# Preparation of the last group's weights done per sample pair, with its own semaphores and a reordered tail on all engines

A Trainium2 kernel in raw Bass, reviewed for correctness before it was run.

## The reference

~~~python
import numpy as np
import jax
import jax.numpy as jnp
def _softmax(x, axis=-1):
    return jax.nn.softmax(x, axis=axis)
def _gelu(x):
    return jax.nn.gelu(x, approximate=True)
def _silu(x):
    return jax.nn.silu(x)
def _sigmoid(x):
    return jax.nn.sigmoid(x)
def _layernorm(x, axis=-1, eps=1e-05):
    m = jnp.mean(x, axis=axis, keepdims=True)
    v = jnp.var(x, axis=axis, keepdims=True)
    return (x - m) / jnp.sqrt(v + eps)
def _scatter_add(tgt, idx, src, axis=0):
    return tgt.at[idx].add(src)
def _segment_sum(src, seg, n):
    return jax.ops.segment_sum(src, seg, n)
kernel_name = 'mk_cond_resid_d1_seqx_r4_586c96'
def setup_inputs(seed: int=0):
    np.random.seed(seed)
    _w = jnp.asarray
    def _rec_inputs():
        import jax
        import jax.numpy as jnp
        _rk = jax.random.key(seed)
        x = -0.0003929 + 0.9999 * jax.random.normal(jax.random.fold_in(_rk, 1), (128, 64, 1024), jnp.float32)
        _lenS = 64 - jax.random.randint(jax.random.fold_in(_rk, 7), (128,), 0, max(1, 64 // 4) + 1, jnp.int32)
        _lenS2 = 64 - jax.random.randint(jax.random.fold_in(_rk, 8), (128,), 0, max(1, 64 // 4) + 1, jnp.int32)
        cond_512 = 0.00782532 + 1.00527 * jax.random.normal(jax.random.fold_in(_rk, 11), (128, 128), jnp.float32)
        return (x, cond_512)
    x, cond_512 = _rec_inputs()
    def _L0_cond_setup():
        import jax, jax.numpy as jnp
        from jax import lax
        import numpy as np
        CIN, COUT, K, STYLE_DIM = (64, 64, 3, 128)
        N_LAYERS = 4
        TYPES = ('same', 'upsample', 'same', 'downsample')
        SCALE = 1.0 / float(np.sqrt(CIN * K ** 2))
        EPS = 1e-08
        _BK = np.array([1.0, 3.0, 3.0, 1.0], dtype=np.float32)
        BLUR_K = _BK / _BK.sum()
        def _blur(x, kern, pad):
            B, C, _ = x.shape
            xp = jnp.pad(x, ((0, 0), (0, 0), (pad[0], pad[1])))
            w = jnp.broadcast_to(kern.astype(x.dtype)[None, None, :], (C, 1, kern.shape[0]))
            return lax.conv_general_dilated(xp, w, (1,), 'VALID', feature_group_count=C, dimension_numbers=('NCH', 'OIH', 'NCH'))
        def _conv_same(x, w):
            p = (K - 1) // 2
            return lax.conv_general_dilated(x[None], w, (1,), [(p, p)], dimension_numbers=('NCH', 'OIH', 'NCH'))[0]
        def _conv_down(x, w):
            return lax.conv_general_dilated(x[None], w, (2,), 'VALID', dimension_numbers=('NCH', 'OIH', 'NCH'))[0]
        def _conv_up(x, w_t):
            return lax.conv_transpose(x[None], w_t, (2,), 'VALID', dimension_numbers=('NCH', 'IOH', 'NCH'), transpose_kernel=True)[0]
        def _layer(x, style, w, b, mw, mb, typ):
            s = style @ mw.T + mb
            weight = SCALE * w * s[:, None, :, None]
            demod = lax.rsqrt(jnp.sum(weight * weight, axis=(2, 3)) + EPS)
            weight = weight * demod[:, :, None, None]
            blur_k = jnp.asarray(BLUR_K)
            if typ == 'same':
                out = jax.vmap(_conv_same)(x, weight) + b[None, :, None]
            elif typ == 'upsample':
                out = jax.vmap(_conv_up)(x, weight.transpose(0, 2, 1, 3)) + b[None, :, None]
                out = _blur(out, 2.0 * blur_k, (1, 1))
            elif typ == 'downsample':
                xb = _blur(x, blur_k, (2, 2))
                out = jax.vmap(_conv_down)(xb, weight) + b[None, :, None]
            else:
                raise NotImplementedError(typ)
            return out
        key = jax.random.key(seed)
        ks = jax.random.split(key, 6)
        B, L = (16, 1024)
        return {'x': jax.random.normal(ks[0], (B, CIN, L), dtype=jnp.float32), 'style': jax.random.normal(ks[1], (B, STYLE_DIM), dtype=jnp.float32), 'weights': jax.random.normal(ks[2], (N_LAYERS, COUT, CIN, K), dtype=jnp.float32), 'biases': jax.random.normal(ks[3], (N_LAYERS, COUT), dtype=jnp.float32) * 0.1, 'mod_w': jax.random.normal(ks[4], (N_LAYERS, CIN, STYLE_DIM), dtype=jnp.float32) / np.sqrt(STYLE_DIM), 'mod_b': 1.0 + 0.1 * jax.random.normal(ks[5], (N_LAYERS, CIN), dtype=jnp.float32)}
    _L0_cond_all = _L0_cond_setup()
    _L0_cond_in = {k: v for k, v in _L0_cond_all.items() if k in ('weights', 'biases', 'mod_w', 'mod_b')}
    del _L0_cond_all
    return {'x': x, 'cond_512': cond_512, 'L0_cond_weights': _L0_cond_in['weights'], 'L0_cond_biases': _L0_cond_in['biases'], 'L0_cond_mod_w': _L0_cond_in['mod_w'], 'L0_cond_mod_b': _L0_cond_in['mod_b']}
def reference(x, cond_512, L0_cond_weights, L0_cond_biases, L0_cond_mod_w, L0_cond_mod_b):
    import jax
    import jax.numpy as jnp
    def _L0_cond_ref(x, style, weights, biases, mod_w, mod_b):
        import jax, jax.numpy as jnp
        from jax import lax
        import numpy as np
        CIN, COUT, K, STYLE_DIM = (64, 64, 3, 128)
        N_LAYERS = 4
        TYPES = ('same', 'upsample', 'same', 'downsample')
        SCALE = 1.0 / float(np.sqrt(CIN * K ** 2))
        EPS = 1e-08
        _BK = np.array([1.0, 3.0, 3.0, 1.0], dtype=np.float32)
        BLUR_K = _BK / _BK.sum()
        def _blur(x, kern, pad):
            B, C, _ = x.shape
            xp = jnp.pad(x, ((0, 0), (0, 0), (pad[0], pad[1])))
            w = jnp.broadcast_to(kern.astype(x.dtype)[None, None, :], (C, 1, kern.shape[0]))
            return lax.conv_general_dilated(xp, w, (1,), 'VALID', feature_group_count=C, dimension_numbers=('NCH', 'OIH', 'NCH'))
        def _conv_same(x, w):
            p = (K - 1) // 2
            return lax.conv_general_dilated(x[None], w, (1,), [(p, p)], dimension_numbers=('NCH', 'OIH', 'NCH'))[0]
        def _conv_down(x, w):
            return lax.conv_general_dilated(x[None], w, (2,), 'VALID', dimension_numbers=('NCH', 'OIH', 'NCH'))[0]
        def _conv_up(x, w_t):
            return lax.conv_transpose(x[None], w_t, (2,), 'VALID', dimension_numbers=('NCH', 'IOH', 'NCH'), transpose_kernel=True)[0]
        def _layer(x, style, w, b, mw, mb, typ):
            s = style @ mw.T + mb
            weight = SCALE * w * s[:, None, :, None]
            demod = lax.rsqrt(jnp.sum(weight * weight, axis=(2, 3)) + EPS)
            weight = weight * demod[:, :, None, None]
            blur_k = jnp.asarray(BLUR_K)
            if typ == 'same':
                out = jax.vmap(_conv_same)(x, weight) + b[None, :, None]
            elif typ == 'upsample':
                out = jax.vmap(_conv_up)(x, weight.transpose(0, 2, 1, 3)) + b[None, :, None]
                out = _blur(out, 2.0 * blur_k, (1, 1))
            elif typ == 'downsample':
                xb = _blur(x, blur_k, (2, 2))
                out = jax.vmap(_conv_down)(xb, weight) + b[None, :, None]
            else:
                raise NotImplementedError(typ)
            return out
        out = x
        for i, typ in enumerate(TYPES):
            out = _layer(out, style, weights[i], biases[i], mod_w[i], mod_b[i], typ)
        return out
    x = x + _L0_cond_ref(x, cond_512, L0_cond_weights, L0_cond_biases, L0_cond_mod_w, L0_cond_mod_b)
    return x
_drawn_inputs = setup_inputs
def setup_inputs(seed=0):
    import zlib
    import numpy as np
    out = dict(_drawn_inputs(seed))
    spreads = {}
    factors = {}
    for name, (base, spread) in spreads.items():
        noise = np.random.default_rng([zlib.crc32(name.encode()), seed]).standard_normal(out[name].shape)
        drawn = base * np.exp(spread * noise) if base else spread * noise
        out[name] = jnp.asarray(drawn.astype(out[name].dtype))
    for name, factor in factors.items():
        out[name] = (out[name] * factor).astype(out[name].dtype)
    return out
~~~

## The kernel before

This version passed the check below.

Parts that the change does not touch are left out, as marked.

~~~python
from contextlib import ExitStack
import concourse.bass as bass
from concourse import mybir
ALU = mybir.AluOpType
ACT = mybir.ActivationFunctionType
F32 = mybir.dt.float32
F32R = mybir.dt.float32r
B = 128
C = 64
NG = 4
NGR = B // NG
NC = NG * C
Q = 2
NQ = B // Q
H = 256
XW = H + 2
EC = 32
XR = 3
XH = 3
TR = 2
YR = 2
NP = 4
NX = 9
JUNK = 20
EPS = 1e-8 * (C * 9)
PROLOGUE = [(0, 0), (0, 1), (0, 2), (0, 3), (0, 4), (0, 5), (0, 6), (1, 0), (1, 1)]
FIRST = [[(1, 2), (1, 3)], [(1, 4), (1, 5), (1, 6)], [(2, 0), (2, 1)], [(2, 2), (2, 3), (3, 0), (3, 1)]]
SLOTS = [[(1, 4), (1, 5), (1, 6)], [(2, 2)], [(2, 3)], [(3, 0), (3, 1)]]
S0, W0, W1, S2, W2, W3, W4 = range(7)
PARTS = [slice(S0, W1 + 1), slice(S2, W3 + 1)]
# ... lines 31 to 34 left out
ORDER = PROLOGUE + [x for b in range(B) for x in units_of(b)]
PLACE = {x: n for n, x in enumerate(ORDER)}
def build(nc, xin, xe, cw, a2, b1, q3, ed, wt2, wt, m2, m301, eye, out, oute):
    with ExitStack() as ctx:
        def sb(name, shape, dt=F32):
            return ctx.enter_context(nc.sbuf_tensor(name, shape, dt))
        def sem(name):
            return ctx.enter_context(nc.semaphore(name))
        X = sb("X", [128, XR, Q, 4, XW])
        xh = sb("xh", [128, XH, Q, 3, XW], F32R)
        xl = sb("xl", [128, XH, Q, 3, XW], F32R)
        T = sb("T", [128, TR, Q, 2, H])
        Wf = sb("Wf", [128, 2, 7, 128])
        W = sb("W", [128, 2, 7, 2, 2, 2, 128], F32R)
        M = sb("M", [128, 2, 2, 128], F32R)
# ... lines 50 to 56 left out
        ID = sb("ID", [128, 2, 128])
# ... lines 58 to 66 left out
        E = sb("E", [128, 4, 3, 128])
        MS = sb("MS", [128, 2 * 128 + 8])
        EYE = sb("EYE", [128, 128])
        S = sb("S", [128, 4, B])
        DD = sb("DD", [128, 4, B])
        RR = sb("RR", [128, 4, B])
# ... lines 73 to 82 left out
        XE = sb("XE", [128, B, 8])
        EP = sb("EP", [128, B, 3])
        ZE = sb("ZE", [128, EC, 7])
        Y = sb("Y", [128, EC, 12])
        U = sb("U", [128, EC, 10])
        HH = sb("HH", [128, EC, 10])
# ... lines 89 to 93 left out
        WT = Tw[0:64, 0:768].rearrange("p (l t m) -> p l t m", l=4, t=3)
        A2f = Tw[:, 768:1280]
        Cf = Tw[:, 1280:1792].rearrange("p (d m) -> p d m", d=4)
        SQ = X[0:64, XR - 1].rearrange("p q e k -> p (q e k)")[:, 0:1536].rearrange("p (l t m) -> p l t m", l=4, t=3)
        M301 = flat3(Wf, 0, 384)
        eyes = [EYE[:]] + [flat3(Wf, a, a + 128) for a in (384, 512, 640)]
        ST = MS[:, 128:256]
        BB = MS[:, 256:264].rearrange("p (k l) -> p k l", k=2)
        b1w = flat(b1s, 0, 4 * C).rearrange("p (s c) -> p s c", s=4)
        B1hw, B1lw = (t[:].rearrange("p a v b -> p (a v b)") for t in (B1h, B1l))
        XS = flat(b1s, 0, 8 * EC).rearrange("p (b n) -> p b n", n=8)
        XB = flat(b1s, 8 * EC, 15 * EC).rearrange("p (b n) -> p b n", n=7)
        Y2 = flat(RR, 0, 10 * EC).rearrange("p (b n) -> p b n", n=10)
        def psum(name):
            return ctx.enter_context(nc.psum_tensor(name, [128, 512], F32))
        pg = [psum(f"pg{i}") for i in range(NP)]
        pe_ = psum("pe")
        py = [psum(f"py{i}") for i in range(YR)]
        ps = psum("ps")
        pm = ps[:, 0:H]
        RP = pe_[:, 128:512].rearrange("p (l b) -> p l b", l=3)
        kp = pe_[0:64, 128:256]
        scales = {2: pg[3][:, 0:128], 3: pg[2][:, 0:128], 0: ps[:, 0:128], 1: ps[:, 128:256]}
        s_in = {n: sem("i_" + n) for n in ("m2", "m301", "wt2", "wt", "q3", "a2", "cw", "b1", "ed", "xe", "eye")}
        s_x = [sem(f"x{i}") for i in range(XR)]
        s_st = [sem(f"st{i}") for i in range(TR)]
        s_w = [sem("w0"), sem("w1")]
        s_w0, s_w1 = sem("w00"), sem("w01")
        s_h0, s_l0, s_sa = sem("h0"), sem("l0"), sem("sa")
        s_xh, s_xl = sem("xh"), sem("xl")
        s_s, s_cd = sem("s"), sem("cd")
        s_a, s_ae, s_p, s_y, s_eo = (sem(n) for n in ("a", "ae", "p", "y", "eo"))
        s_c, s_ce = sem("c"), sem("ce")
        s_q3f, s_q3h, s_q3l = sem("q3f"), sem("q3h"), sem("q3l")
        s_q2h, s_q2l, s_gh, s_gl, s_wh, s_wl = (sem(n) for n in ("q2h", "q2l", "gh", "gl", "wh", "wl"))
        s_id = sem("id")
        s_e, s_ed = sem("e"), sem("ed")
        s_a2, s_cl, s_b1d = sem("a2l"), sem("cl"), sem("b1d")
        s_pp, s_ch, s_eps, s_ms, s_sq, s_ss, s_rr, s_sc, s_k0, s_b1, s_j, s_ey, s_vh, s_vl, s_k = (
            sem(n) for n in ("pp", "ch", "eps", "ms", "sq", "ss", "rr", "sc", "k0", "b1", "j", "ey", "vh", "vl", "k"))
        PP_S2, PP_E2, PP_S3, PP_S01, PP_B1, PP_E01, PP_E3, PP_K1, PP_K2, PP_K3 = range(1, 11)
        SC_S3, SC_D32, SC_D21, SC_D, SC_K2, SC_K3, SC_CV = range(1, 8)
        K_A2, K_B1, K_C, K_K1 = 1, 2, 3, 4
        AT = {2: 0, 0: 1, 1: 2, 3: 3}
        L = {0: 0, 1: 1, 3: 2, 2: 3}
        r32 = lambda ap: ap.bitcast(F32)
        def bc(ap, n):
            return ap.unsqueeze(2).to_broadcast([ap.shape[0], ap.shape[1], n])
        def bc2(ap, n):
            return ap.rearrange("p (a b) -> p a b", a=2).unsqueeze(2).to_broadcast([ap.shape[0], 2, n * C, 2])
        def split_mm(eng, o, wh_, wl_, rh, rl, first, last, onto=False):
            eng.matmul(o, wh_, rh, start=first, stop=False, skip_group_check=onto)
            eng.matmul(o, wh_, rl, start=False, stop=False, skip_group_check=onto)
            return eng.matmul(o, wl_, rh, start=False, stop=last, skip_group_check=onto)
        def lone_mm(eng, o, wh_, wl_, r, first, last):
            eng.matmul(o, wh_, r, start=first, stop=False)
            return eng.matmul(o, wl_, r, start=False, stop=last)
        def lone_low(eng, h, f):
            return eng.tensor_tensor(h, f, r32(h), ALU.subtract)
        gs = lambda ap, g: ap[:, g * NG:(g + 1) * NG]
        bank = lambda ap, v: ap[:, 0:256 * v].rearrange("p (a v m) -> p a v m", a=2, v=v)
        cols = lambda ap: ap.rearrange("p a (m b) -> p a m b", b=2) if len(ap.shape) == 3 else ap.rearrange(
            "p a v (m b) -> p a (v m) b", b=2)
        cnt = lambda g, u: PLACE[g, u] + 1
        q3b = lambda: q3s[:].rearrange("p v o -> p (v o)").unsqueeze(2).to_broadcast([128, 2 * C, 2])
        q3d = lambda g, a: D32[:, g * NG + 2 * a:g * NG + 2 * a + 2].unsqueeze(1).to_broadcast([128, 2 * C, 2])
        taps_of = lambda g, t, k: W[:, g % 2, PARTS[k], t, :, 0].rearrange("p v a m -> p a v m")
        lo, hi = slice(0, 64), slice(64, 128)
        two = lambda ap: ap.rearrange("p (l b) -> p l b", l=2)
        crossed = lambda g: 16 * (NX * (g // 2 + 1) - (3 if g == NGR - 1 else 0))
        block = ctx.enter_context(nc.Block())
        @block.sync
        def _(sp):
            for n, dst, src in (("m2", MS[:], m2),
                                ("m301", M301, m301),
                                ("q3", q3s[:], q3.rearrange("p (k o) -> p k o", k=2)),
                                ("b1", b1w, b1.rearrange("p (s c) -> p s c", s=4)),
                                ("a2", A2f, a2)):
                sp.dma_start(dst, src).then_inc(s_in[n], 16)
            def load(n):
                if n == XR - 1:
                    sp.wait_ge(s_pp, PP_E3)
# ... lines 176 to 179 left out
            def store(n):
                sp.wait_ge(s_y, Q * (n + 1))
                sp.dma_start(out[n * Q:(n + 1) * Q].rearrange("b p e k -> p b e k"), T[:, n % TR]
                             ).then_inc(s_st[n % TR], 16)
            def cross(g, k):
                w = r32(W[:, g % 2])
                sp.wait_ge(s_wh, 3 * g + k + 1)
                sp.wait_ge(s_wl, 3 * g + k + 1)
                a = slice(0 if g else 1, 2)
                if k == 0:
                    sp.dma_start(w[hi, S0:W1 + 1, :, a, 1], w[lo, S0:W1 + 1, :, a, 0]).then_inc(s_w[g % 2], 16)
                    sp.dma_start(w[lo, S0, :, a, 1], w[hi, W0, :, a, 0]).then_inc(s_w[g % 2], 16)
                    sp.dma_start(w[lo, W1, :, a, 1], w[hi, W0, :, a, 0]).then_inc(s_w[g % 2], 16)
                elif k == 1:
                    sp.dma_start(w[hi, S2:W3 + 1, :, a, 1], w[lo, S2:W3 + 1, :, a, 0]).then_inc(s_w[g % 2], 16)
                    sp.dma_start(w[lo, W2, :, a, 1], w[hi, W1, :, a, 0]).then_inc(s_w[g % 2], 16)
                    sp.dma_start(w[lo, W3:W4 + 1, :, a, 1], w[hi, W2:W3 + 1, :, a, 0]).then_inc(s_w[g % 2], 16)
                else:
                    sp.dma_start(w[lo, W4, :, a, 0], r32(M[lo, :, a])).then_inc(s_w[g % 2], 16)
                    sp.dma_start(w[hi, W4, :, a, 1], r32(M[lo, :, a])).then_inc(s_w[g % 2], 16)
                    sp.dma_start(w[lo, S2, :, a, 1], r32(M[hi, :, a])).then_inc(s_w[g % 2], 16)
            load(0)
            for n, dst, src in (("cw", Cf, cw.rearrange("p (d m) -> p d m", d=4)),
                                ("ed", E[:], ed.rearrange("p (l t m) -> p l t m", l=4, t=3))):
                sp.dma_start(dst, src).then_inc(s_in[n], 16)
            sp.wait_ge(s_k0, K_B1)
            for p in (lo, hi):
                sp.dma_start(r32(B1dh[p, :]), r32(B1hw[lo, 2 * C:11 * C])).then_inc(s_b1d, 16)
            sp.wait_ge(s_b1, 1)
            for p in (lo, hi):
                sp.dma_start(r32(B1dl[p, :]), r32(B1lw[lo, 2 * C:11 * C])).then_inc(s_b1d, 16)
            load(1)
            load(2)
            sp.dma_start(XE[:], xe).then_inc(s_in["xe"], 16)
            w = r32(W[:, 0])
            sp.wait_ge(s_h0, 1)
            sp.wait_ge(s_l0, 1)
            sp.dma_start(w[hi, S0:W1 + 1, :, 0, 1], w[lo, S0:W1 + 1, :, 0, 0]).then_inc(s_w0, 16)
            sp.dma_start(w[lo, S0, :, 0, 1], w[hi, W0, :, 0, 0]).then_inc(s_w0, 16)
            sp.dma_start(w[lo, W1, :, 0, 1], w[hi, W0, :, 0, 0]).then_inc(s_w1, 16)
            for k in range(3):
                cross(0, k)
            for g in range(NGR):
                n = NG // Q * g
                if n + XR < NQ:
                    load(n + XR)
                last = g + 2 == NGR
                if last:
                    cross(g + 1, 0)
                if n:
                    store(n - 1)
                if last:
                    cross(g + 1, 1)
                elif g + 1 < NGR:
                    for k in range(3):
                        cross(g + 1, k)
                if n + 1 + XR < NQ:
                    load(n + 1 + XR)
                store(n)
            sp.wait_ge(s_ed, 5 * (B // EC))
            sp.dma_start(oute, EP[:]).then_inc(s_eo, 16)
            n = NQ - 1
            for q in range(Q):
                sp.wait_ge(s_y, Q * n + q + 1)
                sp.dma_start(out[n * Q + q], T[:, n % TR, q]).then_inc(s_st[n % TR], 16)
            for i in range(TR):
                sp.wait_ge(s_st[i], 16 * (len(range(i, NQ, TR)) + (Q - 1 if i == n % TR else 0)))
            sp.wait_ge(s_eo, 16)
        @block.tensor
        def _(pe):
            def taps(b, o, e, js, onto=False):
                g, i = divmod(b, NG)
                n, q = divmod(b, Q)
                for k, (j, start, stop) in enumerate(js):
                    w = [W[:, g % 2, j, t, i // 2].rearrange("p r (o b) -> p (r o) b", b=2)[:, :, i % 2]
                         for t in range(2)]
                    m = split_mm(pe, o, w[0], w[1], xh[:, n % XH, q, e, k:k + H], xl[:, n % XH, q, e, k:k + H], start, stop, onto)
                return m
            def conv_shared(b):
                g, i = divmod(b, NG)
                n, q = divmod(b, Q)
                if b == 0:
                    pe.wait_ge(s_h0, 2)
                    pe.wait_ge(s_l0, 2)
                    pe.wait_ge(s_w0, 16 * 2)
                    pe.wait_ge(s_vh, 2)
                    pe.wait_ge(s_vl, 2)
                elif i == 0 or b == Q:
                    pe.wait_ge(s_wh, 3 * g + 2)
                    pe.wait_ge(s_wl, 3 * g + 2)
                    pe.wait_ge(s_w[g % 2], crossed(g))
                if b == B - NG:
                    pe.wait_ge(s_vh, 3)
                    pe.wait_ge(s_vl, 3)
                if q == 0:
                    pe.wait_ge(s_xh, n + 1)
                    pe.wait_ge(s_xl, n + 1)
                if b:
                    pe.wait_ge(s_ae, b)
                taps(b, pm, XO, ((S0, True, False), (S2, False, False), (W4, False, True))).then_inc(s_a, 1)
            def conv_rest(b):
                pe.wait_ge(s_ae, b + 1)
                if b == 0:
                    pe.wait_ge(s_w1, 16)
                o = py[b % YR]
                taps(b, o[:, H:2 * H], XO1, ((W1, False, False), (W3, False, True)), True)
                taps(b, o[:, 0:H], XE0, ((W0, False, False), (W2, False, False), (W4, False, True)), True).then_inc(s_p, 1)
            def unit(g, u):
                n = PLACE[g, u]
                o = [bank(pg[n % NP], 1)[:, :, 0]] if u in (1, 6) else [bank(pg[n % NP], 2)[:, :, v] for v in range(2)]
                if n >= NP:
                    h, v = ORDER[n - NP]
                    if v < 2:
                        pe.wait_ge(s_q2l, 2 * h + v + 1)
                    elif v < 4:
                        pe.wait_ge(s_gl, 3 * h + 2 * v - 3)
                    else:
                        pe.wait_ge(s_ce, n - NP + 1)
                def a_(p, d):
                    return [t[:, 256 * p + 128 * d:256 * p + 128 * d + 128] for t in (A2h, A2l)]
                def b_(o, v, p, first, last):
                    if p < 2:
                        w = [t[:, 2 * v - p + 1].rearrange("p r i -> p (r i)") for t in (B1h, B1l)]
                        return split_mm(pe, o, *w, Q2h[:, :, p], Q2l[:, :, p], first, last)
                    w = [t[:, (0, 4 * C, 7 * C)[v - 1]:(2 * C, 6 * C, 9 * C)[v - 1]] for t in (B1dh, B1dl)]
                    return lone_mm(pe, o, *w, Q2h[:, :, 2], first, last)
                def c_(o, v, p, first, last):
                    d = v - p
                    if p < 3:
# ... lines 309 to 454 left out
        def _(act):
            act.dma_start(WT[:, 0], wt2.rearrange("p (t m) -> p t m", t=3)).then_inc(s_in["wt2"], 16)
            act.dma_start(WT[:, 1:4], wt.rearrange("p (l t m) -> p l t m", l=3, t=3)).then_inc(s_in["wt"], 16)
            act.dma_start(EYE[:], eye).then_inc(s_in["eye"], 16)
            def x_high(n):
                act.wait_ge(s_x[n % XR], 16 * (n // XR + 1))
                act.wait_ge(s_s, n + 1)
                if n >= XH:
                    act.wait_ge(s_p, Q * (n - XH + 1))
                act.copy(xh[:, n % XH], X[:, n % XR, :, 1:4]).then_inc(s_xh, 1)
            def shared_copy(b):
                act.wait_ge(s_a, b + 1)
                if b >= YR:
# ... lines 468 to 470 left out
            def result(b):
                n, q = divmod(b, Q)
                act.wait_ge(s_p, b + 1)
                if q == 0 and n >= TR:
                    act.wait_ge(s_st[n % TR], 16 * (n // TR))
# ... lines 476 to 484 left out
            def q3_high(g):
                act.wait_ge(s_q3f, g + 1)
                if g:
                    act.wait_ge(s_c, cnt(g - 1, 1))
                act.copy(Q3h[:], Q3f[:]).then_inc(s_q3h, 1)
            def high(g, u):
                act.wait_ge(s_ce, cnt(g, u))
                k = 1 if u == 1 else 2
                src = bank(pg[PLACE[g, u] % NP], k)
                if u < 2:
                    if g:
                        act.wait_ge(s_c, cnt(g - 1, 3))
                    act.copy(Q2h[:, :, 2 * u:2 * u + k], src).then_inc(s_q2h, 1)
                else:
                    if g:
                        act.wait_ge(s_c, cnt(g - 1, 6))
                    act.copy(Gh[:, :, 2 * u - 4:2 * u - 2], src).then_inc(s_gh, 1)
            def w_high(g, k):
                if k < 2:
                    act.wait_ge(s_cd, 2 * g + k + 1)
                    if g >= 2:
                        act.wait_ge(s_p, NG * (g - 1))
                    act.copy(taps_of(g, 0, k), Wf[:, :, PARTS[k]]).then_inc(s_wh, 1)
                else:
                    act.wait_ge(s_ce, cnt(g, 6))
                    if g:
                        act.wait_ge(s_w[(g - 1) % 2], crossed(g - 1))
                    act.copy(M[:, 0], Wf[:, :, W4]).then_inc(s_wh, 1)
            def pair_high(a, k):
                s_ = (s_wh if a else s_h0)
                if k < 2:
                    act.wait_ge(s_cd, k + 1)
                    act.copy(W[:, 0, PARTS[k], 0, a, 0], Wf[:, a, PARTS[k]]).then_inc(s_, 1)
                else:
                    act.wait_ge(s_ce, cnt(0, 6))
                    act.copy(M[:, 0, a], Wf[:, a, W4]).then_inc(s_, 1)
            def square(a, e):
                return act.activation(SQ[:, a:e].rearrange("p l t (d m) -> p (l t) d m", d=2),
                                      WT[:, a:e].rearrange("p l t m -> p (l t) m").unsqueeze(2).to_broadcast(
                                          [64, 3 * (e - a), 2, C]), ACT.Square).then_inc(s_sq, 1)
            def root(r, e):
                return act.activation(r, e, ACT.Abs_reciprocal_sqrt, bias=eps[:, 0:1]).then_inc(s_rr, 1)
            act.wait_ge(s_eps, 1)
            act.activation(RR[:, 0, 0:1], eps[:], ACT.Abs_reciprocal_sqrt)
            act.wait_ge(s_in["wt2"], 16)
            square(0, 1)
            act.wait_ge(s_in["m2"], 16)
            act.wait_ge(s_pp, PP_S2)
            act.activation(tmp[0:64, L[2]], scales[2][0:64], ACT.Square, bias=BB[0:64, 1, 2:3]).then_inc(s_ss, 1)
# ... lines 534 to 537 left out
            act.wait_ge(s_in["a2"], 16)
            act.copy(A2h[:], A2f).then_inc(s_k0, 1)
            act.wait_ge(s_in["q3"], 16)
            act.wait_ge(s_sc, SC_D32)
            for i in range(NG):
                m = act.mul(Q3h[:, i // 2].rearrange("p v (o b) -> p v o b", b=2)[:, :, :, i % 2], q3s[:], D32[:, i:i + 1])
            m.then_inc(s_q3h, 1)
            act.wait_ge(s_pp, PP_S01)
            for l in (2, 1):
                act.activation(S[:, l], scales[l], ACT.Identity, bias=BB[:, 1, l:l + 1]).then_inc(s_sa, 1)
            act.wait_ge(s_pp, PP_B1)
            act.wait_ge(s_ms, 1)
# ... lines 550 to 555 left out
            act.wait_ge(s_in["cw"], 16)
            act.copy(Ch[:], Cf).then_inc(s_k0, 1)
            high(0, 0)
            high(0, 1)
            act.wait_ge(s_pp, PP_E01)
            root(RR[:, 0:2], two(py[1][:, 0:256]))
            act.activation(S[:, 0], scales[0], ACT.Identity, bias=BB[:, 1, 0:1]).then_inc(s_sa, 1)
            act.wait_ge(s_pp, PP_E3)
            root(RR[:, 2], py[0][:, 0:128])
# ... lines 565 to 575 left out
            m = act.copy(W[lo, 0, W3:W4 + 1, 0, 0, 1], Wf[hi, 0, W2:W3 + 1])
            m.then_inc(s_vh, 1)
            for p, d, r, q in ((lo, W4, 0, lo), (hi, W4, 1, lo), (lo, S2, 1, hi)):
                m = act.copy(W[p, 0, d, 0, 0, r], Wf[q, 0, W4])
            m.then_inc(s_vh, 1)
            for k in range(3):
                pair_high(1, k)
# ... lines 583 to 591 left out
            result(0)
            w_high(1, 0)
            result(1)
            shared_copy(2)
            w_high(1, 1)
            w_high(1, 2)
            high(2, 0)
            high(2, 1)
            q3_full(3)
            q3_high(3)
            shared_copy(3)
            x_high(2)
            high(2, 2)
            high(2, 3)
            high(3, 0)
            high(3, 1)
            q3_full(4)
            for b in range(NG, B):
                g, i = divmod(b, NG)
                result(b - 2)
                n = b // Q + 1
                if b % Q == 0 and n < NQ:
                    x_high(n)
                last = g + 2 == NGR
                if last:
                    shared_copy(b)
                for x in units_of(b):
                    if x[1] == 4:
                        w_high(x[0], 0)
                    elif x[1] < 4:
                        high(*x)
                if not last:
                    shared_copy(b)
                for x in units_of(b):
                    if x[1] == 4:
                        w_high(x[0], 1)
                        w_high(x[0], 2)
                        if last:
                            for p, d, r, q in ((lo, W4, 0, lo), (hi, W4, 1, lo), (lo, S2, 1, hi)):
                                m = act.copy(W[p, (g + 1) % 2, d, 0, :, r], Wf[q, :, W4])
                            m.then_inc(s_vh, 1)
                if i == 1 and g + 3 < NGR:
                    q3_high(g + 3)
                if i == 3 and g + 4 < NGR:
                    q3_full(g + 4)
            result(B - 2)
            result(B - 1)
        @block.gpsimd
        def _(pool):
            pool.memset(eps[:], EPS).then_inc(s_eps, 1)
            for t in (B1hw, B1lw):
                pool.memset(r32(t[:, 0:C]), 0.0)
                m = pool.memset(r32(t[:, 11 * C:12 * C]), 0.0)
            m.then_inc(s_ms, 1)
            for d in range(2):
                pool.memset(r32(W[lo, d, W0, :, :, 1]), 0.0)
            for r in range(XR - 1):
                pool.memset(X[:, r, :, 3, XW - 1:XW], 0.0)
# ... lines 650 to 664 left out
            def q3_low(g):
                pool.wait_ge(s_q3h, g + 1)
                pool.tensor_tensor(Q3l[:], Q3f[:, :, 0], r32(Q3h[:, :, 0]), ALU.subtract).then_inc(s_q3l, 1)
                pool.wait_ge(s_q3l, 2 * g + 1)
                lone_low(pool, Q3h[hi, :, 1], Q3f[hi, :, 1]).then_inc(s_q3l, 1)
                pool.wait_ge(s_q3l, 2 * g + 2)
            def identity(g):
# ... lines 672 to 675 left out
            def columns(n):
# ... lines 677 to 680 left out
                pool.tensor_tensor(x[:, :, 3, 0:XW - 1], x[:, :, 0, 1:XW], x[:, :, 1, 0:XW - 1], ALU.subtract)
                pool.tensor_tensor(x[:, :, 2], x[:, :, 0], x[:, :, 1], ALU.subtract).then_inc(s_s, 1)
            def x_low(n):
                pool.wait_ge(s_xh, n + 1)
                pool.tensor_tensor(xl[:, n % XH], X[:, n % XR, :, 1:4], r32(xh[:, n % XH]), ALU.subtract).then_inc(s_xl, 1)
            pool.wait_ge(s_sc, SC_D21)
            columns(0)
            pool.wait_ge(s_k0, K_C)
            pool.tensor_tensor(Cl[:], Cf, r32(Ch[:]), ALU.subtract).then_inc(s_cl, 1)
            q3_full(1)
            pool.wait_ge(s_k, 1)
# ... lines 692 to 694 left out
            q3_low(1)
            pool.wait_ge(s_vl, 2)
            pool.wait_ge(s_c, cnt(1, 1))
            columns(1)
            q3_full(2)
            identity(1)
            x_low(1)
            q3_low(2)
            for b in range(B):
                g, i = divmod(b, NG)
                n = b // Q + 2
                if b % Q == 0 and XR - 1 <= n < NQ:
                    columns(n)
                if i == 1 and g + 3 < NGR:
                    q3_low(g + 3)
                if i == 3 and g + 2 < NGR:
                    identity(g + 2)
        @block.vector
        def _(dve):
            chain = [0]
            def link(ins):
                chain[0] += 1
                ins.then_inc(s_ch, 1)
                dve.wait_ge(s_ch, chain[0])
            def reached(ins):
                ins.then_inc(s_sc, 1)
            tt = dve.tensor_tensor
            bias = lambda l: BB[:, 0, l:l + 1]
            def x_low(n):
                dve.wait_ge(s_xh, n + 1)
                tt(xl[:, n % XH], X[:, n % XR, :, 1:4], r32(xh[:, n % XH]), ALU.subtract).then_inc(s_xl, 1)
            def full(g, u):
                n = PLACE[g, u]
                dve.wait_ge(s_c, n + 1)
                k = 1 if u in (1, 6) else 2
                src = cols(bank(pg[n % NP], k))
                if u < 2:
# ... lines 732 to 734 left out
                elif u < 6:
                    if g:
                        dve.wait_ge(s_wh, 3 * g)
                        dve.wait_ge(s_wl, 3 * g)
                    v = slice(W0, W1 + 1) if u == 4 else slice(W2, W3 + 1)
                    m = tt(cols(Wf[:, :, v]), src, bc2(gs(S[:, 0], g), k), ALU.mult)
# ... lines 741 to 746 left out
                else:
                    dve.wait_ge(s_cd, 2 * g + 2)
                    m = tt(cols(Wf[lo, :, W4:W4 + 1]), cols(bank(pg[n % NP], 1)[lo]), bc2(gs(S[lo, 0], g), k), ALU.mult)
                m.then_inc(s_ce, 1)
            def low(g, u):
                k = 1 if u == 1 else 2
                src = bank(pg[PLACE[g, u] % NP], k)
                if u == 0:
                    dve.wait_ge(s_q2h, 2 * g + 1)
                    tt(Q2l[:], src, r32(Q2h[:, :, 0:2]), ALU.subtract).then_inc(s_q2l, 1)
                elif u == 1:
                    dve.wait_ge(s_q2h, 2 * g + 2)
                    lone_low(dve, Q2h[hi, :, 2], src[hi, :, 0]).then_inc(s_q2l, 1)
                elif u == 2:
                    dve.wait_ge(s_gh, 2 * g + 1)
                    tt(Gl[:, :, 0:2], src, r32(Gh[:, :, 0:2]), ALU.subtract).then_inc(s_gl, 1)
                else:
                    dve.wait_ge(s_gh, 2 * g + 2)
                    tt(Gl[:, :, 2], src[:, :, 0], r32(Gh[:, :, 2]), ALU.subtract).then_inc(s_gl, 1)
                    lone_low(dve, Gh[hi, :, 3], src[hi, :, 1]).then_inc(s_gl, 1)
            def w_sum(g, k):
                if k == 0:
                    dve.wait_ge(s_ce, cnt(g, 4))
                    tt(Wf[:, :, S0], Wf[:, :, W0], Wf[:, :, W1], ALU.add).then_inc(s_cd, 1)
                else:
                    dve.wait_ge(s_ce, cnt(g, 5))
                    tt(Wf[:, :, S2], Wf[:, :, W2], Wf[:, :, W3], ALU.add)
                    tt(Wf[hi, :, W4], Wf[hi, :, W1], Wf[hi, :, W2], ALU.add).then_inc(s_cd, 1)
            def w_low(g, k):
                dve.wait_ge(s_wh, 3 * g + k + 1)
                if k < 2:
                    m = tt(taps_of(g, 1, k), Wf[:, :, PARTS[k]], r32(taps_of(g, 0, k)), ALU.subtract)
                else:
                    m = tt(M[:, 1], Wf[:, :, W4], r32(M[:, 0]), ALU.subtract)
                m.then_inc(s_wl, 1)
            def edge_in(c):
                cs = slice(c * EC, (c + 1) * EC)
                tt(XS, XE[:, cs, :], bc(S[:, 0, cs], 8), ALU.mult).then_inc(s_ed, 1)
            def edge(c, k, half):
# ... lines 786 to 810 left out
                elif k == 2:
# ... lines 812 to 814 left out
                    dve.scalar_tensor_tensor(out=XB, in0=Y1[:, :, 0:7], scalar=0.125, in1=bc(S[:, 3, cs], 7),
                                             op0=ALU.mult, op1=ALU.mult).then_inc(s_ed, 1)
                else:
                    dve.scalar_tensor_tensor(out=EP[:, cs], in0=Y1[:, :, 0:3], scalar=BB[:, 0, 3:4], in1=XE[:, cs, 1:4],
                                             op0=ALU.add, op1=ALU.add).then_inc(s_ed, 1)
# ... lines 820 to 822 left out
                if k == 0:
                    return dve.scalar_tensor_tensor(out=t, in0=e, scalar=EPS, in1=RR[:, l], op0=ALU.add, op1=ALU.mult)
                if k == 1:
                    return dve.scalar_tensor_tensor(out=t, in0=t, scalar=-0.5, in1=RR[:, l], op0=ALU.mult, op1=ALU.mult)
                return dve.scalar_tensor_tensor(out=DD[:, l], in0=t, scalar=1.5, in1=RR[:, l], op0=ALU.add, op1=ALU.mult)
            def pair_low(a, k):
                dve.wait_ge(s_wh if a else s_h0, k + 1)
                if k < 2:
                    m = tt(W[:, 0, PARTS[k], 1, a, 0], Wf[:, a, PARTS[k]], r32(W[:, 0, PARTS[k], 0, a, 0]), ALU.subtract)
                else:
                    m = tt(M[:, 1, a], Wf[:, a, W4], r32(M[:, 0, a]), ALU.subtract)
                m.then_inc(s_wl if a else s_l0, 1)
            def pair_lows(k):
                if k == 1:
                    for p, d, q, e in ((hi, slice(S2, W3 + 1), lo, slice(S2, W3 + 1)), (lo, slice(W2, W2 + 1), hi, slice(W1, W1 + 1)),
                                       (lo, slice(W3, W4 + 1), hi, slice(W2, W3 + 1))):
                        m = tt(W[p, 0, d, 1, 0, 1], Wf[q, 0, e], r32(W[q, 0, e, 0, 0, 0]), ALU.subtract)
                else:
                    dve.wait_ge(s_h0, 3)
                    for p, d, r, q in ((lo, W4, 0, lo), (hi, W4, 1, lo), (lo, S2, 1, hi)):
                        m = tt(W[p, 0, d, 1, 0, r], Wf[q, 0, W4], r32(M[q, 0, 0]), ALU.subtract)
                m.then_inc(s_vl, 1)
            def units_full(g):
                full(g, 4)
                w_sum(g, 0)
                full(g, 5)
                w_low(g, 0)
                dve.wait_ge(s_id, g + 1)
                tt(Wf[lo, :, W2], Wf[lo, :, W2], ID[lo], ALU.add).then_inc(s_ce, 1)
                w_sum(g, 1)
                full(g, 6)
            dve.memset(r32(A2h[:]), 0.0).then_inc(s_j, 1)
            for d in range(2):
                dve.memset(r32(W[hi, d, W4, :, :, 0]), 0.0)
            stt = dve.scalar_tensor_tensor
            dve.wait_ge(s_in["m2"], 16)
# ... lines 859 to 870 left out
            dve.wait_ge(s_k0, K_A2)
            tt(A2l[:], A2f, r32(A2h[:]), ALU.subtract).then_inc(s_a2, 1)
            dve.wait_ge(s_q3f, 1)
            dve.wait_ge(s_q3h, 1)
            tt(Q3l[:], Q3f[:, :, 0], r32(Q3h[:, :, 0]), ALU.subtract).then_inc(s_q3l, 1)
            lone_low(dve, Q3h[hi, :, 1], Q3f[hi, :, 1]).then_inc(s_q3l, 1)
            dve.wait_ge(s_sa, 2)
            reached(tt(D21[:], S[:, 1], S[:, 2], ALU.mult))
            dve.wait_ge(s_k0, K_B1)
            dve.wait_ge(s_ms, 1)
            tt(B1lw[:, C:11 * C].rearrange("p (m h c) -> p m h c", m=5, h=2),
               py[0][:, 0:5 * C].rearrange("p (m c) -> p m c", m=5).unsqueeze(2).to_broadcast([128, 5, 2, C]),
               r32(B1hw[:, C:11 * C]).rearrange("p (m h c) -> p m h c", m=5, h=2), ALU.subtract).then_inc(s_b1, 1)
            dve.wait_ge(s_sc, SC_D21)
            full(0, 0)
# ... lines 886 to 902 left out
            reached(stt(out=inv3[:], in0=py[0][:, 0:128], scalar=EPS, in1=DD[:, L[3]], op0=ALU.add, op1=ALU.mult))
            dve.wait_ge(s_sa, 3)
            full(0, 4)
            w_sum(0, 0)
            full(0, 5)
            pair_low(0, 0)
            dve.wait_ge(s_id, 1)
            tt(Wf[lo, :, W2], Wf[lo, :, W2], ID[lo], ALU.add).then_inc(s_ce, 1)
            w_sum(0, 1)
            full(0, 6)
# ... lines 913 to 954 left out
            full(3, 1)
            low(3, 0)
            low(3, 1)
            dve.wait_ge(s_xl, 2)
            x_low(2)
            for b in range(NG, B):
                g, i = divmod(b, NG)
                us = units_of(b)
                n = (b + 1) // Q
                first = g + 2 >= NGR
                if first and b % Q == 1 and n < NQ and b != B - 2 * NG + 1:
                    x_low(n)
                if i == 1 and g + 1 < NGR:
                    w_low(g + 1, 1)
                for x in us:
                    full(*x)
                    if x[1] in (4, 5):
                        w_sum(x[0], x[1] - 4)
                if not first and b % Q == 1 and n < NQ:
                    x_low(n)
                for x in us:
                    if x[1] < 4:
                        low(*x)
                if b == B - 2 * NG:
                    x_low(n + 1)
                if i == 0 and g + 1 < NGR:
                    w_low(g + 1, 0)
                elif i == 1 and g + 1 < NGR:
                    w_low(g + 1, 2)
                    if g + 2 == NGR:
                        for p, d, r, q in ((lo, W4, 0, lo), (hi, W4, 1, lo), (lo, S2, 1, hi)):
                            m = tt(W[p, (g + 1) % 2, d, 1, :, r], Wf[q, :, W4], r32(M[q, 0]), ALU.subtract)
                        m.then_inc(s_vl, 1)
                if i == 2:
                    if g % 2 == 1:
                        edge(*divmod(g // 2, 4), 0)
                    if g % 2 == 0 or g == NGR - 1:
                        edge(*divmod((g - 1) // 2, 4), 1)
def layouts(x, cond_512, w, bia, mw, mb):
    import numpy as np
    f = np.float32
    B, C, L = x.shape
    xp = np.zeros((B, C, L + 8), f); xp[:, :, 4:L + 4] = x
    xin = xp.reshape(B, C, XW, 2, 2).transpose(0, 4, 1, 3, 2).reshape(B, 128, 2, XW)
    xe = np.concatenate([xp[:, :, 3:11], xp[:, :, L - 3:L + 5][:, :, ::-1]], axis=1).transpose(1, 0, 2)
# ... lines 1000 to 1034 left out
_ORDER = ["xin", "xe", "cw", "a2", "b1", "q3", "ed", "wt2", "wt", "m2", "m301", "eye"]
def kernel(x, cond_512, L0_cond_weights, L0_cond_biases, L0_cond_mod_w, L0_cond_mod_b):
# ... lines 1037 to 1043 left out
    args = [nc.dram_tensor(f"in_{n}", d[n].shape, F32, kind="ExternalInput").ap() for n in _ORDER]
    out = nc.dram_tensor("out_0", (B, 128, 2, H), F32, kind="ExternalOutput").ap()
    oute = nc.dram_tensor("out_1", (128, B, 3), F32, kind="ExternalOutput").ap()
# ... lines 1047 to 1054 left out
~~~

## The change

The weights of the last group of four samples are rounded, split into high and low parts and copied across partition halves one sample pair at a time. The first pair's convolutions then need only that pair's weights. New counters `s_hl`, `s_ll` and `s_wz` track the two pairs, and the centre tap `M` is rounded first. The last two input roundings move on ScalarE, one later and one earlier, and two GpSimd column passes are held back behind VectorE's weight work.

~~~diff
--- before.py
+++ after.py
@@ -118,9 +118,10 @@
         s_x = [sem(f"x{i}") for i in range(XR)]
         s_st = [sem(f"st{i}") for i in range(TR)]
         s_w = [sem("w0"), sem("w1")]
         s_w0, s_w1 = sem("w00"), sem("w01")
-        s_h0, s_l0, s_sa = sem("h0"), sem("l0"), sem("sa")
+        s_h0, s_l0, s_sa, s_hl, s_ll = (sem(n) for n in ("h0", "l0", "sa", "hl", "ll"))
+        s_wz = [sem("wz0"), sem("wz1")]
         s_xh, s_xl = sem("xh"), sem("xl")
         s_s, s_cd = sem("s"), sem("cd")
         s_a, s_ae, s_p, s_y, s_eo = (sem(n) for n in ("a", "ae", "p", "y", "eo"))
         s_c, s_ce = sem("c"), sem("ce")
@@ -159,9 +160,9 @@
         q3d = lambda g, a: D32[:, g * NG + 2 * a:g * NG + 2 * a + 2].unsqueeze(1).to_broadcast([128, 2 * C, 2])
         taps_of = lambda g, t, k: W[:, g % 2, PARTS[k], t, :, 0].rearrange("p v a m -> p a v m")
         lo, hi = slice(0, 64), slice(64, 128)
         two = lambda ap: ap.rearrange("p (l b) -> p l b", l=2)
-        crossed = lambda g: 16 * (NX * (g // 2 + 1) - (3 if g == NGR - 1 else 0))
+        crossed = lambda g: 16 * NX * (g // 2 + 1)
         block = ctx.enter_context(nc.Block())
         @block.sync
         def _(sp):
             for n, dst, src in (("m2", MS[:], m2),
@@ -197,8 +198,21 @@
                 else:
                     sp.dma_start(w[lo, W4, :, a, 0], r32(M[lo, :, a])).then_inc(s_w[g % 2], 16)
                     sp.dma_start(w[hi, W4, :, a, 1], r32(M[lo, :, a])).then_inc(s_w[g % 2], 16)
                     sp.dma_start(w[lo, S2, :, a, 1], r32(M[hi, :, a])).then_inc(s_w[g % 2], 16)
+            def last_cross(a):
+                w = r32(W[:, (NGR - 1) % 2])
+                sw = s_wz[a]
+                sp.wait_ge(s_hl, 2 * a + 1)
+                sp.wait_ge(s_ll, 2 * a + 1)
+                sp.dma_start(w[hi, S0:W1 + 1, :, a, 1], w[lo, S0:W1 + 1, :, a, 0]).then_inc(sw, 16)
+                sp.dma_start(w[lo, S0, :, a, 1], w[hi, W0, :, a, 0]).then_inc(sw, 16)
+                sp.dma_start(w[lo, W1, :, a, 1], w[hi, W0, :, a, 0]).then_inc(sw, 16)
+                sp.wait_ge(s_hl, 2 * a + 2)
+                sp.wait_ge(s_ll, 2 * a + 2)
+                sp.dma_start(w[hi, S2:W3 + 1, :, a, 1], w[lo, S2:W3 + 1, :, a, 0]).then_inc(sw, 16)
+                sp.dma_start(w[lo, W2, :, a, 1], w[hi, W1, :, a, 0]).then_inc(sw, 16)
+                sp.dma_start(w[lo, W3:W4 + 1, :, a, 1], w[hi, W2:W3 + 1, :, a, 0]).then_inc(sw, 16)
             load(0)
             for n, dst, src in (("cw", Cf, cw.rearrange("p (d m) -> p d m", d=4)),
                                 ("ed", E[:], ed.rearrange("p (l t m) -> p l t m", l=4, t=3))):
                 sp.dma_start(dst, src).then_inc(s_in[n], 16)
@@ -224,13 +238,13 @@
                 if n + XR < NQ:
                     load(n + XR)
                 last = g + 2 == NGR
                 if last:
-                    cross(g + 1, 0)
+                    last_cross(0)
                 if n:
                     store(n - 1)
                 if last:
-                    cross(g + 1, 1)
+                    last_cross(1)
                 elif g + 1 < NGR:
                     for k in range(3):
                         cross(g + 1, k)
                 if n + 1 + XR < NQ:
@@ -263,15 +277,18 @@
                     pe.wait_ge(s_l0, 2)
                     pe.wait_ge(s_w0, 16 * 2)
                     pe.wait_ge(s_vh, 2)
                     pe.wait_ge(s_vl, 2)
+                elif g == NGR - 1 and q == 0:
+                    pe.wait_ge(s_hl, 2 * (i // Q) + 2)
+                    pe.wait_ge(s_ll, 2 * (i // Q) + 2)
+                    pe.wait_ge(s_wz[i // Q], 16 * 6)
+                    pe.wait_ge(s_vh, 3)
+                    pe.wait_ge(s_vl, 3)
                 elif i == 0 or b == Q:
                     pe.wait_ge(s_wh, 3 * g + 2)
                     pe.wait_ge(s_wl, 3 * g + 2)
                     pe.wait_ge(s_w[g % 2], crossed(g))
-                if b == B - NG:
-                    pe.wait_ge(s_vh, 3)
-                    pe.wait_ge(s_vl, 3)
                 if q == 0:
                     pe.wait_ge(s_xh, n + 1)
                     pe.wait_ge(s_xl, n + 1)
                 if b:
@@ -517,8 +534,12 @@
                     act.copy(W[:, 0, PARTS[k], 0, a, 0], Wf[:, a, PARTS[k]]).then_inc(s_, 1)
                 else:
                     act.wait_ge(s_ce, cnt(0, 6))
                     act.copy(M[:, 0, a], Wf[:, a, W4]).then_inc(s_, 1)
+            def last_high(a, k):
+                act.wait_ge(s_cd, 2 * (NGR - 1) + k + 1)
+                act.wait_ge(s_p, NG * (NGR - 2))
+                act.copy(W[:, (NGR - 1) % 2, PARTS[k], 0, a, 0], Wf[:, a, PARTS[k]]).then_inc(s_hl, 1)
             def square(a, e):
                 return act.activation(SQ[:, a:e].rearrange("p l t (d m) -> p (l t) d m", d=2),
                                       WT[:, a:e].rearrange("p l t m -> p (l t) m").unsqueeze(2).to_broadcast(
                                           [64, 3 * (e - a), 2, C]), ACT.Square).then_inc(s_sq, 1)
@@ -609,28 +630,38 @@
             for b in range(NG, B):
                 g, i = divmod(b, NG)
                 result(b - 2)
                 n = b // Q + 1
-                if b % Q == 0 and n < NQ:
+                last = B - 2 * NG
+                if b % Q == 0 and b <= last:
                     x_high(n)
-                last = g + 2 == NGR
-                if last:
+                if b == last:
                     shared_copy(b)
+                    w_high(NGR - 1, 2)
+                    last_high(0, 0)
+                    continue
+                if b == last + 1:
+                    last_high(0, 1)
                 for x in units_of(b):
                     if x[1] == 4:
                         w_high(x[0], 0)
                     elif x[1] < 4:
                         high(*x)
-                if not last:
-                    shared_copy(b)
+                shared_copy(b)
                 for x in units_of(b):
                     if x[1] == 4:
                         w_high(x[0], 1)
                         w_high(x[0], 2)
-                        if last:
-                            for p, d, r, q in ((lo, W4, 0, lo), (hi, W4, 1, lo), (lo, S2, 1, hi)):
-                                m = act.copy(W[p, (g + 1) % 2, d, 0, :, r], Wf[q, :, W4])
-                            m.then_inc(s_vh, 1)
+                if b == last + 1:
+                    last_high(1, 0)
+                    last_high(1, 1)
+                    for p, d, r, q in ((lo, W4, 0, lo), (hi, W4, 1, lo), (lo, S2, 1, hi)):
+                        m = act.copy(W[p, (NGR - 1) % 2, d, 0, :, r], Wf[q, :, W4])
+                    m.then_inc(s_vh, 1)
+                elif b == last + 2:
+                    x_high(n)
+                elif b == last + 3:
+                    x_high(n + 1)
                 if i == 1 and g + 3 < NGR:
                     q3_high(g + 3)
                 if i == 3 and g + 4 < NGR:
                     q3_full(g + 4)
@@ -703,8 +734,12 @@
             for b in range(B):
                 g, i = divmod(b, NG)
                 n = b // Q + 2
                 if b % Q == 0 and XR - 1 <= n < NQ:
+                    if i == 2 and g == NGR - 3:
+                        pool.wait_ge(s_wl, 3 * (g + 1) + 2)
+                    elif i == 2 and g == NGR - 2:
+                        pool.wait_ge(s_ll, 4)
                     columns(n)
                 if i == 1 and g + 3 < NGR:
                     q3_low(g + 3)
                 if i == 3 and g + 2 < NGR:
@@ -831,8 +866,12 @@
                     m = tt(W[:, 0, PARTS[k], 1, a, 0], Wf[:, a, PARTS[k]], r32(W[:, 0, PARTS[k], 0, a, 0]), ALU.subtract)
                 else:
                     m = tt(M[:, 1, a], Wf[:, a, W4], r32(M[:, 0, a]), ALU.subtract)
                 m.then_inc(s_wl if a else s_l0, 1)
+            def last_low(a, k):
+                dve.wait_ge(s_hl, 2 * a + k + 1)
+                w = W[:, (NGR - 1) % 2, PARTS[k], :, a, 0]
+                tt(w[:, :, 1], Wf[:, a, PARTS[k]], r32(w[:, :, 0]), ALU.subtract).then_inc(s_ll, 1)
             def pair_lows(k):
                 if k == 1:
                     for p, d, q, e in ((hi, slice(S2, W3 + 1), lo, slice(S2, W3 + 1)), (lo, slice(W2, W2 + 1), hi, slice(W1, W1 + 1)),
                                        (lo, slice(W3, W4 + 1), hi, slice(W2, W3 + 1))):
@@ -963,9 +1002,9 @@
                 n = (b + 1) // Q
                 first = g + 2 >= NGR
                 if first and b % Q == 1 and n < NQ and b != B - 2 * NG + 1:
                     x_low(n)
-                if i == 1 and g + 1 < NGR:
+                if i == 1 and g + 2 < NGR:
                     w_low(g + 1, 1)
                 for x in us:
                     full(*x)
                     if x[1] in (4, 5):
@@ -976,16 +1015,21 @@
                     if x[1] < 4:
                         low(*x)
                 if b == B - 2 * NG:
                     x_low(n + 1)
-                if i == 0 and g + 1 < NGR:
+                    last_low(0, 0)
+                elif b == B - 2 * NG + 1:
+                    last_low(0, 1)
+                    last_low(1, 0)
+                    last_low(1, 1)
+                    dve.wait_ge(s_wh, 3 * (NGR - 1) + 1)
+                    for p, d, r, q in ((lo, W4, 0, lo), (hi, W4, 1, lo), (lo, S2, 1, hi)):
+                        m = tt(W[p, (NGR - 1) % 2, d, 1, :, r], Wf[q, :, W4], r32(M[q, 0]), ALU.subtract)
+                    m.then_inc(s_vl, 1)
+                elif i == 0 and g + 1 < NGR:
                     w_low(g + 1, 0)
                 elif i == 1 and g + 1 < NGR:
                     w_low(g + 1, 2)
-                    if g + 2 == NGR:
-                        for p, d, r, q in ((lo, W4, 0, lo), (hi, W4, 1, lo), (lo, S2, 1, hi)):
-                            m = tt(W[p, (g + 1) % 2, d, 1, :, r], Wf[q, :, W4], r32(M[q, 0]), ALU.subtract)
-                        m.then_inc(s_vl, 1)
                 if i == 2:
                     if g % 2 == 1:
                         edge(*divmod(g // 2, 4), 0)
                     if g % 2 == 0 or g == NGR - 1:
~~~

## The check

The check is the build for the chip, then a run in the instruction-level simulator with its race detector on. The run must end, and the outputs must be finite and agree with the reference within bounds. The ways it can end:

A. it passes
B. a data race: two accesses to the same memory (SBUF, PSUM or DRAM) that nothing orders, a PSUM bank conflict among them
C. a semaphore race: a wait that different increments can meet, or an increment or clear that is not ordered with a wait and can change what the wait sees
D. deadlock or hang: instructions wait on each other for ever, whether the build finds the cycle, the simulator stops, or the run times out
E. NaN or inf turns up in an output or on the way
F. wrong values: finite, but they differ from the reference by more than the check allows
G. a read of memory that was never written or still holds another tile's data, or an access out of bounds
H. the build refuses the kernel: no space, an operand or instruction that the hardware rules do not allow, or a check of the builder such as low-precision accumulation
I. the chip stops the program with an error

## The review, before the run

Numbers used throughout: `NGR` = 32, so the last group is 31. It uses `W` slot 1 and samples 124 to 127. Its units (31,4), (31,5), (31,6) run at b = 120.

**Counts on the old semaphores.** `s_wh` ends group 30 at 93. `w_high(NGR - 1, 2)` makes it 94, and VectorE waits for `3 * (NGR - 1) + 1` = 94. `s_wl` stops at 93. `full(31, u)` needs 93 of each. No visible code still waits for the missing increments: `w_low(31, 1)` is cut by `g + 2 < NGR`, and parts 0 and 2 by the new `if`/`elif` arms. `crossed` loses its special case. Its largest visible arguments are 30 (16·9·16 = 2304 on `s_w[0]`, 16 groups of nine DMAs) and 29 on `s_w[1]`. `crossed(31)` would hang, but samples 124 and 126 take the new branch, and 125 and 127 match neither branch.

**New counts.** ScalarE raises `s_hl` in the order (0,0), (0,1), (1,0), (1,1), and VectorE raises `s_ll` in the same order. SyncE waits for 1, 2, 3, 4. TensorE waits for 2 at sample 124 and 4 at sample 126. Each `s_wz[a]` gets six DMAs, 96, and only the full 96 is waited for. `s_vh` and `s_vl` reach 3 once, as before.

**Reuse of `W` slot 1.** Group 29 reads it last. `last_high` waits `s_p` ≥ 4·30 = 120, so samples up to 119 are done. `last_low` follows through `s_hl`, and the DMAs follow through both counters. The vh copies and the vl subtractions come later on the same engines. Earlier cross DMAs into the slot are ordered through TensorE's wait for `crossed(29)`.

**Coverage of `W`.** `last_high` and `last_low` fill r = 0 for both parts on all partitions. `last_cross` fills r = 1 except lo S2 and hi W4. The vh and vl copies write those two and lo W4 r = 0. The remaining lo W0 r = 1 and hi W4 r = 0 keep their zeros. Pair 1's writes and TensorE's reads of pair 0 use disjoint bytes.

**`M` and `Wf`.** `w_high(31, 2)` waits for `cnt(31, 6)` and for the group 30 crossing that read `M`. VectorE needs only `M[:, 0]`, so the absent `M[:, 1]` is never read. The self-produced `Wf` reads are ordered through ScalarE's waits.

**Inputs.** `x_high(61)` runs at b = 120, 62 at the end of 122, and 63 (`n + 1`, n = 62) at the end of 123. Nothing is skipped or doubled. Their `s_p` needs are 118, 120 and 122. `x_low(61)`, (62), (63) run on VectorE at 120, 123 and 125, after them.

**Deadlock, the place deserving least trust.** GpSimd at b = 118 waits `s_wl` ≥ 92, from `w_low(30, 1)` at VectorE's b = 117. It then makes `identity(31)`, first needed at VectorE's b = 120. At b = 122 it waits `s_ll` ≥ 4 before `columns(63)`. That needs ScalarE through the end of 121's `last_high` calls, while `x_high(63)` is only at ScalarE's 123. There is no cycle.

VectorE at 121 now depends on `shared_copy(121)`, hence on `conv_shared(121)`, which needs only the copy of sample 120 and inputs already split. SyncE issues `load(63)` before `last_cross(0)`. `store(59)` sits between the pairs, needs `result(119)` at ScalarE's 121, and is first required by `result(122)` at 124. `store(58)`, which `result(120)` needs, was issued in the previous trip.

`continue` at b = 120 skips only unit work that the new calls replace; i = 0 there, so no q3 step is lost. Waiting for unit (31,6) before `result(119)` was already the old order.

**Shapes and numerics.** The `[128, 3, 128]` slices match `pair_high` and `pair_low`, and the DMAs match the prologue's. High and low values are computed by the same formulas. Four more semaphores stay below the 256 on the core, of which some are reserved. No PSUM access gains a new partner.

The remaining doubt is in the omitted TensorE loop, if it held another use of the changed counts.

A 91%, B 3%, C 1%, D 3%, E 0.3%, F 0.8%, G 0.3%, H 0.5%, I 0.1%.

Forecast: A

## The result

The version passed the check. It also gave the right result on a Trainium2 chip.

## An earlier try

An earlier version of this change failed with a semaphore race:

~~~text
SemaphoreRace: PE (I-6694) waits for semaphore $117 w1 >= 2256, which can be met by SP (I-782) (incremented it to 2176), SP (I-783) (incremented it to 2192), SP (I-784) (incremented it to 2208), SP (I-787) (incremented it to 2224), SP (I-788) (incremented it to 2240), SP (I-789) (incremented it to 2256) and also by SP (I-787) (incremented it to 2224), SP (I-788) (incremented it to 2240), SP (I-789) (incremented it to 2256), SP (I-794) (incremented it to 2272), SP (I-795) (incremented it to 2288), SP (I-796) (incremented it to 2304): on hardware the wait may pass after either.
~~~

From that version to this one:

~~~diff
--- before.py
+++ after.py
@@ -114,18 +114,19 @@
         RP = pe_[:, 128:512].rearrange("p (l b) -> p l b", l=3)
         kp = pe_[0:64, 128:256]
         scales = {2: pg[3][:, 0:128], 3: pg[2][:, 0:128], 0: ps[:, 0:128], 1: ps[:, 128:256]}
         s_in = {n: sem("i_" + n) for n in ("m2", "m301", "wt2", "wt", "q3", "a2", "cw", "b1", "ed", "xe", "eye")}
         s_x = [sem(f"x{i}") for i in range(XR)]
         s_st = [sem(f"st{i}") for i in range(TR)]
         s_w = [sem("w0"), sem("w1")]
         s_w0, s_w1 = sem("w00"), sem("w01")
         s_h0, s_l0, s_sa, s_hl, s_ll = (sem(n) for n in ("h0", "l0", "sa", "hl", "ll"))
+        s_wz = [sem("wz0"), sem("wz1")]
         s_xh, s_xl = sem("xh"), sem("xl")
         s_s, s_cd = sem("s"), sem("cd")
         s_a, s_ae, s_p, s_y, s_eo = (sem(n) for n in ("a", "ae", "p", "y", "eo"))
         s_c, s_ce = sem("c"), sem("ce")
         s_q3f, s_q3h, s_q3l = sem("q3f"), sem("q3h"), sem("q3l")
         s_q2h, s_q2l, s_gh, s_gl, s_wh, s_wl = (sem(n) for n in ("q2h", "q2l", "gh", "gl", "wh", "wl"))
         s_id = sem("id")
         s_e, s_ed = sem("e"), sem("ed")
         s_a2, s_cl, s_b1d = sem("a2l"), sem("cl"), sem("b1d")
@@ -155,19 +156,18 @@
         cols = lambda ap: ap.rearrange("p a (m b) -> p a m b", b=2) if len(ap.shape) == 3 else ap.rearrange(
             "p a v (m b) -> p a (v m) b", b=2)
         cnt = lambda g, u: PLACE[g, u] + 1
         q3b = lambda: q3s[:].rearrange("p v o -> p (v o)").unsqueeze(2).to_broadcast([128, 2 * C, 2])
         q3d = lambda g, a: D32[:, g * NG + 2 * a:g * NG + 2 * a + 2].unsqueeze(1).to_broadcast([128, 2 * C, 2])
         taps_of = lambda g, t, k: W[:, g % 2, PARTS[k], t, :, 0].rearrange("p v a m -> p a v m")
         lo, hi = slice(0, 64), slice(64, 128)
         two = lambda ap: ap.rearrange("p (l b) -> p l b", l=2)
         crossed = lambda g: 16 * NX * (g // 2 + 1)
-        last_crossed = lambda a: crossed(NGR - 3) + 16 * 6 * (a + 1)
         block = ctx.enter_context(nc.Block())
         @block.sync
         def _(sp):
             for n, dst, src in (("m2", MS[:], m2),
                                 ("m301", M301, m301),
                                 ("q3", q3s[:], q3.rearrange("p (k o) -> p k o", k=2)),
                                 ("b1", b1w, b1.rearrange("p (s c) -> p s c", s=4)),
                                 ("a2", A2f, a2)):
                 sp.dma_start(dst, src).then_inc(s_in[n], 16)
@@ -195,19 +195,19 @@
                     sp.dma_start(w[hi, S2:W3 + 1, :, a, 1], w[lo, S2:W3 + 1, :, a, 0]).then_inc(s_w[g % 2], 16)
                     sp.dma_start(w[lo, W2, :, a, 1], w[hi, W1, :, a, 0]).then_inc(s_w[g % 2], 16)
                     sp.dma_start(w[lo, W3:W4 + 1, :, a, 1], w[hi, W2:W3 + 1, :, a, 0]).then_inc(s_w[g % 2], 16)
                 else:
                     sp.dma_start(w[lo, W4, :, a, 0], r32(M[lo, :, a])).then_inc(s_w[g % 2], 16)
                     sp.dma_start(w[hi, W4, :, a, 1], r32(M[lo, :, a])).then_inc(s_w[g % 2], 16)
                     sp.dma_start(w[lo, S2, :, a, 1], r32(M[hi, :, a])).then_inc(s_w[g % 2], 16)
             def last_cross(a):
                 w = r32(W[:, (NGR - 1) % 2])
-                sw = s_w[(NGR - 1) % 2]
+                sw = s_wz[a]
                 sp.wait_ge(s_hl, 2 * a + 1)
                 sp.wait_ge(s_ll, 2 * a + 1)
                 sp.dma_start(w[hi, S0:W1 + 1, :, a, 1], w[lo, S0:W1 + 1, :, a, 0]).then_inc(sw, 16)
                 sp.dma_start(w[lo, S0, :, a, 1], w[hi, W0, :, a, 0]).then_inc(sw, 16)
                 sp.dma_start(w[lo, W1, :, a, 1], w[hi, W0, :, a, 0]).then_inc(sw, 16)
                 sp.wait_ge(s_hl, 2 * a + 2)
                 sp.wait_ge(s_ll, 2 * a + 2)
                 sp.dma_start(w[hi, S2:W3 + 1, :, a, 1], w[lo, S2:W3 + 1, :, a, 0]).then_inc(sw, 16)
                 sp.dma_start(w[lo, W2, :, a, 1], w[hi, W1, :, a, 0]).then_inc(sw, 16)
@@ -275,19 +275,19 @@
                 if b == 0:
                     pe.wait_ge(s_h0, 2)
                     pe.wait_ge(s_l0, 2)
                     pe.wait_ge(s_w0, 16 * 2)
                     pe.wait_ge(s_vh, 2)
                     pe.wait_ge(s_vl, 2)
                 elif g == NGR - 1 and q == 0:
                     pe.wait_ge(s_hl, 2 * (i // Q) + 2)
                     pe.wait_ge(s_ll, 2 * (i // Q) + 2)
-                    pe.wait_ge(s_w[g % 2], last_crossed(i // Q))
+                    pe.wait_ge(s_wz[i // Q], 16 * 6)
                     pe.wait_ge(s_vh, 3)
                     pe.wait_ge(s_vl, 3)
                 elif i == 0 or b == Q:
                     pe.wait_ge(s_wh, 3 * g + 2)
                     pe.wait_ge(s_wl, 3 * g + 2)
                     pe.wait_ge(s_w[g % 2], crossed(g))
                 if q == 0:
                     pe.wait_ge(s_xh, n + 1)
                     pe.wait_ge(s_xl, n + 1)
~~~

## Which parts matter

Each of these was run through the same check:

- the change without its part at lines 201 to 232 (from `load(0)`) of the kernel before: deadlocked ("DeadlockException: Deadlock detected! / simulate(): machine quiescent with 6 timeline(s) still parked — deadlock: /   core 0 I-10912: parked on SemWait { wait: SyncWait { sync_type: semaphore, id: 97, ant_name: Some("barrier_Pool_Activation_PE_DVE_SP_release"), wait_mode: sem_ge_imm, wait_value: Some(1), wait_reg: None }, receive_overhead_ns: 11 }")

## Why

**Crossing DMAs of the two pairs.** This is the place that an earlier try decides. There both pairs counted on `s_w[1]`. The count after group 29 is 16·9·15 = 2160, so the pair 0 wait was `last_crossed(0)` = 2160 + 96 = 2256.

The race report says that this wait can be met by SP I-782 to I-784 and I-787 to I-789. It can also be met by I-787 to I-789 with I-794 to I-796. From 2160, the first six increments reach 2256 and are pair 0's six DMAs. The next three, to 2304, are pair 1's first half.

SyncE does not wait for pair 0's DMAs to land before it issues pair 1's. Pair 1's completions could therefore stand in for three of pair 0's, and TensorE would read pair 0's crossed taps too early. The Trainium skill's page "DMA: Bandwidth & Descriptors" describes the same hazard for DMAs in flight on one semaphore and advises one semaphore per in-flight slot.

The passing version has `sw = s_wz[a]` and `pe.wait_ge(s_wz[i // Q], 16 * 6)`. Each counter receives exactly six DMAs, 96 in all, so the wait passes only when all six have landed. Sharing within a pair is harmless because no smaller count is waited for.

**Retired increments.** Group 31 adds one to `s_wh` (`w_high(NGR - 1, 2)`, to 94) and none to `s_wl`, which stays at 93. Every waiter had to follow.

The run without the SyncE part fits this count. There `cross(31, 0)` stays in trip g = 30, ahead of that trip's `store(n - 1)`, and waits for `s_wl` ≥ 94. VectorE's calls at b = 120 and 121 are now `last_low`, which raises `s_ll` and not `s_wl`. SyncE thus waits for an increment that is no longer issued, and TensorE's later wait on `s_wz[0]` at sample 124 has no producer. The tool text names only a timeline parked on a barrier release, so this chain comes from the code.

TensorE's new branch stands before `elif i == 0 or b == Q`. With the order reversed, sample 124 would wait for `s_wh` ≥ 95 and hang (not run).

**Reuse of `W` slot 1.** Group 29 reads it last. `act.wait_ge(s_p, NG * (NGR - 2))` is 120, so samples 0 to 119 are finished before `last_high` writes. VectorE follows through `s_hl`, the DMAs through `s_hl` and `s_ll`. No run lowers the constant; the `s_a` wait of `shared_copy(120)` may give the same order, but the TensorE loop that would settle it is left out.

**`M` and `Wf`.** `w_high(31, 2)` waits for `cnt(31, 6)` and `crossed(30)` = 2304, so group 30's DMAs have left `M`. VectorE's `dve.wait_ge(s_wh, 3 * (NGR - 1) + 1)` waits for 94, which only that rounding reaches. ScalarE issues that rounding before every `last_high`, so the `s_hl` waits in `last_low` already stand behind it; no run shows what dropping this wait does.

**ScalarE's skipped body.** The `continue` at b = 120 keeps the old `w_high(31, 0)` and its fellows from running a second time over the same taps.

**Late input work.** GpSimd at b = 122 waits for `s_ll` ≥ 4, reached at VectorE's b = 121. `x_high(63)` stands at ScalarE's b = 123, after the `last_high` calls at 120 and 121 that VectorE needs. The order has no cycle.

**Not settled.** No run removes the two GpSimd waits or the reordered input roundings, so their need is not shown; the printed lines show no data that the GpSimd waits protect. Sample 124 also waits for `s_vh` and `s_vl` to reach 3, which follow both pairs' rounding, so the printed code spares pair 0 only pair 1's crossing DMAs. No timing is shown.

## On a chip

The version also gave the right result on a Trainium2 chip, so agreement there is shown for that run. A right result on a chip does not by itself prove the ordering of DMA completions: by the skill page on DMA the 16 engines finish independently, so an early pass of a shared count depends on timing. That ordering rests on the code's full-count waits and the race detector.

## The review in hindsight

The forecast was right. The deciding step was "Each `s_wz[a]` gets six DMAs, 96, and only the full 96 is waited for." That is the exact property that separates this version from the earlier try. The review did not add why a single counter for both pairs would fail, namely that SyncE issues pair 1 without waiting for pair 0 to land.

The walk through reuse of `W` slot 1, the coverage of its regions and the `M` ordering holds, except that "fills r = 1 except lo S2 and hi W4" leaves out lo W0, which its later sentence on the kept zeros supplies.

There are two small gaps. "No visible code still waits for the missing increments" was supported mainly by listing where the increments were cut. One waiter that mattered, SyncE's `cross(31, k)` with its `s_wl` waits of 94 and up, was not named as removed. The run without the SyncE part deadlocked, and that count explains it.

The review also gave sample 124's `s_hl` and `s_ll` threshold of 2 without noting that `s_vh` and `s_vl` ≥ 3 make the same sample wait for both pairs' rounding. That affects only the gain, not correctness.

## What to carry to other kernels

When one batch of DMAs is split into two that are waited for separately, check whether the second can be in flight before the first has landed. If so, a shared running count is ambiguous for the first batch even though the totals add up; check that each batch has its own semaphore with a wait for its full count, or that the second is issued only after the first has landed. When a change retires increments of an old semaphore, list every waiter on it on every engine and compare each threshold with the new final value; one waiter left behind can hang the kernel.
